# A change to a kernel

A Trainium2 kernel in raw Bass. Each change is traced through the code before it is run; then its result is given, and at the end why.

## The inputs

The reference program's inputs, by name, type and shape:

~~~text
x: float32 [64, 128, 256]
ctx_1024: float32 [64, 128, 256]
L0_xattn_Wq: float32 [256, 16]
L0_xattn_bq: float32 [16]
L0_xattn_Wout: float32 [256, 256]
L0_xattn_bout: float32 [256]
L0_ffn_w_gate: float32 [704, 256]
L0_ffn_w_up: float32 [704, 256]
L0_ffn_w_down: float32 [256, 704]
~~~

## The kernel

This version passes the check below. Parts that the changes do not touch are left out, as marked.

~~~python
from contextlib import ExitStack
import concourse.bass as bass
from concourse import mybir
ALU = mybir.AluOpType
ACT = mybir.ActivationFunctionType
AX = mybir.AxisListType
RMAX = bass.bass_isa.ReduceOp.max
F32 = mybir.dt.float32
F16 = mybir.dt.float16
BF16 = mybir.dt.bfloat16
U16 = mybir.dt.uint16
U32 = mybir.dt.uint32
P = 128
B, L, D = 64, 128, 256
DH = 16
HEADS = D // DH
FF = 704
K_TOP = 12
BLK = 16
NBX = D // BLK
NBH = FF // BLK
ROWS8 = L // HEADS
LN_EPS = 1e-5
KC = D // P
DCH = 2 * FF // P
LOCH = (FF + P - 1) // P
HALF = FF - (LOCH - 1) * P
UP = 1.0 + 2.0 ** -23
DOWN = 1.0 - 2.0 ** -23
SIXTH = UP / 6.0
TINY = 1e-12
EXP16, ONE16 = 0x7F80, 0x3F80
HALF16 = 0x0040
MAGIC16 = 6 * 128
X_SCALE = 2.0 ** 11
W_TILES = 8
STEPS_A = B // W_TILES
UNITS = W_TILES // 2
GU_CH = 2 * FF // P
SEGS = [(256 * c, 256 * min(2, GU_CH - c)) for c in range(0, GU_CH, 2)] + [(256 * GU_CH + FF * j, FF) for j in range(2)]
WCOLS = 256 * GU_CH + 2 * FF
K_H, K_X, K_S, K_W = 13, 12, 3, 7
def need(eng, sem, count):
    if not isinstance(count, int) or count > 0:
        eng.wait_ge(sem, count)
def high_half(ap):
    return ap.bitcast(U16).rearrange("p (n two) -> p n two", two=2)[:, :, 1]
def build(nc, x, ctx, wq, bq, wout, bout, w_gate, w_up, w_down, out):
    es = ExitStack()
    with es:
        def sb(name, shape, dt=F32):
            return es.enter_context(nc.sbuf_tensor(name, shape, dt))
        def sem(name):
            return es.enter_context(nc.semaphore(name))
        g_dram = nc.dram_tensor("g_scratch", [P, 2 * P], F32, kind="Internal").ap()
        w_dram = nc.dram_tensor("w_scratch", [P, 2 * P], F32, kind="Internal").ap()
        a_dram = nc.dram_tensor("a_scratch", [B * ROWS8, D], F32, kind="Internal").ap()
        xs = sb("xs", [P, B, D])
        ident = sb("ident", [P, P])
        ident16 = sb("ident16", [P, P], F16)
# ... lines 61 to 70 left out
        dT_hi = sb("dT_hi", [P, DCH, D], F16)
        dT_lo = sb("dT_lo", [P, LOCH, D], F16)
        w_raw = sb("w_raw", [P, WCOLS])
# ... lines 74 to 82 left out
        inv_out = sb("inv_out", [P, 1])
        h_fac = sb("h_fac", [P, 2])
        h_tmp = sb("h_tmp", [P, 2])
# ... lines 86 to 108 left out
        attn = sb("attn", [P, 2, D])
        s_bst = sb("s_bst", [P, 2, 6])
        s_mv = sb("s_mv", [P, 2, 2])
        s_ve = sb("s_ve", [P, 2, 1])
        s_r = sb("s_r", [P, 2, 1])
        s_nmr = sb("s_nmr", [P, 2, 1])
        xn = sb("xn", [P, 2, D])
        y_x = sb("y_x", [P, 2, D])
        x_bm = sb("x_bm", [P, 2, 6, NBX])
        x_sh = sb("x_sh", [P, 2, NBX], BF16)
        x_sl = sb("x_sl", [P, 2, NBX], F16)
        xq = sb("xq", [P, 2, 2, D], F16)
        xqT = sb("xqT", [P, 2, 4, P], F16)
        sil = w_raw[:, 0:2 * FF].rearrange("p (a n) -> p a n", a=2)
        hb = sb("hb", [P, 2, FF])
        y_h = sb("y_h", [P, 2, FF])
        h_bm = sb("h_bm", [P, 2, 6, NBH])
        h_sh = sb("h_sh", [P, 2, NBH], BF16)
        h_sl = sb("h_sl", [P, 2, NBH], F16)
        ctx16 = ctx_sb[:, :, :, :].rearrange("p a t d -> p (a t d)").bitcast(F16)
        hq = ctx16[:, 0:4 * FF].rearrange("p (a n) -> p a n", a=2)
        hqT = ctx16[:, 4 * FF:8 * FF].rearrange("p (a c n) -> p a c n", a=2, n=P)
        yo = sb("yo", [P, FF], U16)
        mg = sb("mg", [P, FF], U16)
        rt = sb("rt", [P, FF], BF16)
        qb = sb("qb", [P, FF], BF16)
        yo2 = sb("yo2", [P, D], U16)
        mg2 = sb("mg2", [P, D], U16)
        rt2 = sb("rt2", [P, D], BF16)
        qb2 = sb("qb2", [P, D], BF16)
        ob = sb("ob", [P, 2, D])
        ps = es.enter_context(nc.psum_tensor("ps", [P, 8, 512], F32))
        def bank(k):
            return ps[:, k, :]
        def bank16(k):
            return ps[:, k, :].bitcast(F16).rearrange("p (c n) -> p c n", n=P)
        s = {n: sem(n) for n in (
# ... lines 146 to 149 left out
            "st_steps", "pool_st", "xn_ready", "x_steps", "yx", "lox", "h_steps", "yh", "loh",
            "tb1", "tb2", "ev1", "ev2", "gate_done", "gu_done", "sil_done", "d_done", "f_done")}
        in_loaded = [s["in_loaded0"], s["in_loaded1"]]
        attn_loaded = [s["attn_loaded0"], s["attn_loaded1"]]
        stored = [s["stored0"], s["stored1"]]
        def pairs(eng, step, lo, hi, n0, n1):
            for i in range(lo, 2 * n0):
                step(i, i % 2)
            with eng.Fori(n0, n1) as n:
                step(n * 2, 0)
                step(n * 2 + 1, 1)
            for i in range(2 * n1, hi):
                step(i, i % 2)
        def on(i, lo, hi):
            return not isinstance(i, int) or lo <= i < hi
        def gu_out(p):
            return ps[:, 3 * p:3 * p + 3, :].rearrange("p k n -> p (k n)")
        FILLS = []
# ... lines 168 to 175 left out
        def evacuate_weights(eng, which):
            for f, (kind, part, a, b) in enumerate(FILLS):
# ... lines 178 to 186 left out
                else:
                    dst = (dT_hi if part == 0 else dT_lo)[:, a:a + b, :]
                    eng.activation(dst.rearrange("p c n -> p (c n)"),
                                   src.rearrange("p c n -> p (c n)")[:, 0:b * D], ACT.Copy)
                eng.drain().then_inc(s["w_ev"], 1)
        LOOP_A = (1, STEPS_A // 2)
        LOOP_B = (2, 30)
        block = es.enter_context(nc.Block())
        @block.sync
        def _(sp):
# ... lines 197 to 235 left out
            def step(i, p):
                if on(i, -4, 60):
                    a = i + 4
                    need(sp, s["st_steps"], K_S * (a - 1) - K_S + 1)
                    row = a_dram[bass.ds(a * ROWS8, ROWS8), :]
                    src = bass.AP(a_dram.tensor, row.offset, [[0, HEADS], [D, ROWS8], [1, D]])
                    sp.dma_start(attn[:, p, :], src).then_inc(attn_loaded[p], 16)
                if on(i, 3, 67):
                    j = i - 3
                    sp.wait_ge(s["f_done"], j + 1)
                    sp.dma_start(out[bass.ds(j, 1)].rearrange("a l d -> (a l) d"), ob[:, (p + 1) % 2, :]
                                 ).then_inc(stored[(p + 1) % 2], 16)
            pairs(sp, step, -4, 67, *LOOP_B)
            sp.wait_ge(stored[0], 16 * (B // 2))
            sp.wait_ge(stored[1], 16 * (B // 2))
        @block.gpsimd
        def _(pool):
# ... lines 253 to 282 left out
            def rstd(mv, ve, r, nmr, width, done, base):
                pool.tensor_tensor(nmr, mv[..., 0], neg_one[:, 0:width], ALU.mult)
                pool.tensor_tensor(ve, mv[..., 1], eps_sb[:, 0:width], ALU.add).then_inc(done, 1)
                pool.wait_ge(done, base + 1)
                pool.tensor_tensor(r, ve, neg_half[:, 0:width], ALU.pow).then_inc(done, 1)
                pool.wait_ge(done, base + 2)
                pool.tensor_tensor(nmr, nmr, r, ALU.mult).then_inc(done, 1)
# ... lines 290 to 294 left out
            def keep_v(i, p):
                pool.wait_ge(s["qk_ev"], i + 1)
                pool.tensor_copy(v_all[:, bass.ds(i, 1), :], qk[:, p, 1:2, :]).then_inc(s["v_kept"], 1)
# ... lines 298 to 308 left out
            def step(i, p):
                o = (p + 1) % 2
                if on(i, 1, 65):
                    j = i - 1
                    pool.wait_ge(s["h_steps"], K_H * j + 4)
                    need(pool, s["h_steps"], K_H * (j - 2) + 8)
                    pool.tensor_tensor(y_h[:, o, :].rearrange("p (i b) -> p i b", i=BLK),
                                       hb[:, o, :].rearrange("p (i b) -> p i b", i=BLK),
                                       h_bm[:, o, 2:3, :].broadcast_to([P, BLK, NBH]), ALU.mult).then_inc(s["yh"], 1)
                if on(i, -3, 61):
                    a = i + 3
                    pool.wait_ge(s["st_steps"], K_S * (a + 1))
                    need(pool, s["xn_ready"], a - 1)
                    rstd(s_mv[:, o:o + 1], s_ve[:, o], s_r[:, o], s_nmr[:, o], 1, s["pool_st"], a * 3)
                if on(i, -2, 62):
                    a = i + 2
                    pool.wait_ge(s["x_steps"], K_X * a + 3)
                    pool.tensor_tensor(y_x[:, p, :].rearrange("p (i b) -> p i b", i=BLK),
                                       xn[:, p, :].rearrange("p (b i) -> p i b", i=BLK),
                                       x_bm[:, p, 2:3, :].broadcast_to([P, BLK, NBX]), ALU.mult).then_inc(s["yx"], 1)
                if on(i, 1, 65):
                    j = i - 1
                    pool.wait_ge(s["h_steps"], K_H * j + 12)
                    need(pool, s["tb2"], i + 1)
                    pool.tensor_tensor(hq[:, o, FF:2 * FF].rearrange("p (i b) -> p i b", i=BLK),
                                       qb[:, :].rearrange("p (i b) -> p i b", i=BLK),
                                       h_sl[:, o:o + 1, :].broadcast_to([P, BLK, NBH]), ALU.mult).then_inc(s["loh"], 1)
                if on(i, -2, 62):
                    a = i + 2
                    pool.wait_ge(s["x_steps"], K_X * a + 11)
                    need(pool, s["tb2"], a - 1)
                    pool.tensor_tensor(xq[:, p, 1, :].rearrange("p (i b) -> p i b", i=BLK),
                                       qb2[:, :].rearrange("p (i b) -> p i b", i=BLK),
                                       x_sl[:, p:p + 1, :].broadcast_to([P, BLK, NBX]), ALU.mult).then_inc(s["lox"], 1)
            pairs(pool, step, -4, 67, *LOOP_B)
        @block.scalar
        def _(act):
# ... lines 346 to 383 left out
            def step(i, p):
                o = (p + 1) % 2
                if on(i, 2, 66):
                    j = i - 2
                    act.wait_ge(s["tb1"], j + 1)
                    need(act, s["d_done"], j - 1)
                    act.activation(hqT[:, p, 0:8, :], bank16(6)[:, 0:8, :], ACT.Copy).then_inc(s["ev1"], 1)
                if on(i, -1, 66):
                    act.wait_ge(s["tb2"], i + 2)
                    if on(i, 2, 66):
                        act.activation(hqT[:, p, 8:DCH, :], bank16(6)[:, 0:3, :], ACT.Copy)
                    if on(i, -1, 63):
                        need(act, s["gu_done"], i)
                        act.activation(xqT[:, o, :, :], bank16(6)[:, 4:8, :], ACT.Copy)
                    act.drain().then_inc(s["ev2"], 1)
                if on(i, -3, 61):
                    a = i + 3
                    act.wait_ge(s["pool_st"], 3 * (a + 1))
                    need(act, s["yx"], a - 1)
                    act.activation(xn[:, o:o + 1, :], xs[:, bass.ds(a, 1), :], ACT.Identity,
                                   scale=s_r[:, o, 0:1], bias=s_nmr[:, o, 0:1]).then_inc(s["xn_ready"], 1)
                if on(i, 0, 64):
                    act.wait_ge(s["gate_done"], i + 1)
                    need(act, s["h_steps"], K_H * (i - 2) + 1)
                    act.activation(sil[:, p, :], gu_out(p)[:, 0:FF], ACT.Silu,
                                   scale=inv_gu[:, 0:1]).then_inc(s["sil_done"], 1)
            pairs(act, step, -4, 67, *LOOP_B)
        @block.tensor
        def _(pe):
# ... lines 413 to 457 left out
            def add_g(i, first, final):
                pe.wait_ge(s["qkT_ev"], i + 1)
                pe.matmul(bank(7)[:, 0:P], qkT[:, 1, :], qkT[:, 0, :], start=first, stop=final).then_inc(s["g_done"], 1)
# ... lines 461 to 506 left out
            def gu_bank(i, p, k):
                n0, n1 = 512 * k, min(512 * (k + 1), 2 * FF)
                dst = gu_out(p)[:, n0:n1]
                for c in range(KC):
                    pe.matmul(dst, xqT[:, p, c, :], guT[0][:, c, n0:n1], start=(c == 0), stop=False)
                    pe.matmul(dst, xqT[:, p, c, :], guT[1][:, c, n0:n1], start=False, stop=False)
                    last = pe.matmul(dst, xqT[:, p, KC + c, :], guT[0][:, c, n0:n1], start=False, stop=(c == KC - 1))
                return last
            def step(i, p):
                o = (p + 1) % 2
                if on(i, 2, 66):
                    j = i - 2
                    pe.wait_ge(s["loh"], j + 1)
                    pe.wait_ge(s["h_steps"], K_H * (j + 1))
                    pe.wait_ge(s["ev2"], i + 1)
                    for k in range(8):
                        last = pe.transpose(bank16(6)[:, k, :], hq[:, p, k * P:(k + 1) * P], ident16[:, :])
                    last.then_inc(s["tb1"], 1)
                if on(i, 0, 64):
                    pe.wait_ge(s["ev2"], i + 1)
                    need(pe, s["h_steps"], K_H * (i - 2) + 1)
                    gu_bank(i, p, 0)
                if on(i, -1, 66):
                    if on(i, 2, 66):
                        pe.wait_ge(s["ev1"], i - 1)
                        for k in range(8, DCH):
                            last = pe.transpose(bank16(6)[:, k - 8, :], hq[:, p, k * P:(k + 1) * P], ident16[:, :])
                    else:
                        need(pe, s["ev2"], i + 1)
                    if on(i, -1, 63):
                        a = i + 1
                        pe.wait_ge(s["lox"], a + 1)
                        pe.wait_ge(s["x_steps"], K_X * (a + 1))
                        for k in range(4):
                            last = pe.transpose(bank16(6)[:, 4 + k, :], xq[:, o, k // 2, (k % 2) * P:(k % 2 + 1) * P],
                                                ident16[:, :])
                    last.then_inc(s["tb2"], 1)
                if on(i, 0, 64):
                    gu_bank(i, p, 1).then_inc(s["gate_done"], 1)
                    gu_bank(i, p, 2).then_inc(s["gu_done"], 1)
                if on(i, 2, 66):
                    j = i - 2
                    pe.wait_ge(s["ev2"], i + 2)
                    need(pe, s["f_done"], j)
                    for c in range(DCH):
                        last = pe.matmul(bank(7)[:, 0:D], hqT[:, p, c, :], dT_hi[:, c, :], start=(c == 0),
                                         stop=(c == DCH - 1))
                        if c < LOCH - 1:
                            pe.matmul(bank(7)[:, 0:D], hqT[:, p, c, :], dT_lo[:, c, :], start=False, stop=False)
                        elif c == LOCH - 1:
                            pe.matmul(bank(7)[:, 0:D], hqT[0:HALF, p, c, :], dT_lo[0:HALF, c, :], start=False, stop=False)
                    last.then_inc(s["d_done"], 1)
            pe.wait_ge(s["t_steps"], 16)
            pe.wait_ge(s["w_ev"], len(FILLS))
            pairs(pe, step, -4, 67, *LOOP_B)
        @block.vector
        def _(dve):
# ... lines 564 to 575 left out
            dve.wait_ge(ws, 5)
            dve.tensor_scalar(w_inv[:, :], w_pow[:, :], 2.0 ** -50, 2.0 ** -13, ALU.max, ALU.mult).then_inc(ws, 1)
            dve.wait_ge(ws, 6)
            dve.reciprocal(w_fac[:, :], w_inv[:, :]).then_inc(ws, 1)
            def fp4(y, n, yo, mg, rt, q, sem_, at):
                dve.tensor_scalar(yo[:, 0:n], high_half(y), 1, None, ALU.bitwise_or).then_inc(sem_, 1)
                dve.wait_ge(sem_, at + 1)
                dve.tensor_scalar(mg[:, 0:n], yo[:, 0:n], EXP16, HALF16, ALU.bitwise_and, ALU.bitwise_or).then_inc(sem_, 1)
                dve.wait_ge(sem_, at + 2)
                dve.tensor_scalar(mg[:, 0:n], mg[:, 0:n], float(ONE16 | HALF16), float(MAGIC16), ALU.max,
                                  ALU.add).then_inc(sem_, 1)
                dve.wait_ge(sem_, at + 3)
                dve.tensor_tensor(rt[:, 0:n], yo[:, 0:n].bitcast(BF16), mg[:, 0:n].bitcast(BF16), ALU.add).then_inc(sem_, 1)
                dve.wait_ge(sem_, at + 4)
                return dve.tensor_tensor(q[:, 0:n], rt[:, 0:n], mg[:, 0:n].bitcast(BF16), ALU.subtract).then_inc(sem_, 1)
            base = 7
# ... lines 592 to 610 left out
            dve.tensor_scalar(inv_gu[:, :], w_inv[:, 0:1], 1.0 / X_SCALE, None, ALU.mult)
            dve.tensor_scalar(h_tmp[:, 0:1], w_fac[:, 0:1], w_fac[:, 0:1], 2.0 ** (-5 - 26), ALU.mult, ALU.mult).then_inc(ws, 1)
            dve.tensor_scalar(h_tmp[:, 1:2], w_inv[:, 0:1], w_inv[:, 0:1], 2.0 ** (5 + 26), ALU.mult, ALU.mult).then_inc(ws, 1)
            dve.wait_ge(ws, wend + 2)
            dve.tensor_scalar(h_fac[:, 0:1], h_tmp[:, 0:1], SIXTH * DOWN, None, ALU.mult)
            dve.tensor_scalar(h_fac[:, 1:2], h_tmp[:, 0:1], TINY, None, ALU.mult)
            dve.tensor_scalar(inv_out[:, :], w_inv[:, 1:2], h_tmp[:, 1:2], None, ALU.mult).then_inc(ws, 1)
            def stats_a(i, p, t0, t1):
                if t0 == 0:
# ... lines 620 to 689 left out
            for g in range(4):
                dve.wait_ge(s["t_pe"], 3 + g + (1 if g % 2 == 0 else 0))
                dve.tensor_tensor(a_sb[:, g, :], bank(6 + g // 2)[:, (g % 2) * D:(g % 2 + 1) * D], bout_bc[:, :],
                                  ALU.add).then_inc(ts, 1)
            def step(i, p):
                o = (p + 1) % 2
                hs, xst, st = s["h_steps"], s["x_steps"], s["st_steps"]
                blocks = "p (i b) -> p i b"
                if on(i, 1, 65):
                    j = i - 1
                    h0 = K_H * j
# ... lines 701 to 703 left out
                    dve.scalar_tensor_tensor(out=hb[:, o, :], in0=gu_out(o)[:, FF:2 * FF], scalar=inv_gu[:, 0:1],
                                             in1=sil[:, o, :], op0=ALU.mult, op1=ALU.mult).then_inc(hs, 1)
                    dve.wait_ge(hs, h0 + 1)
                    dve.tensor_reduce(h_bm[:, o, 0, :], hb[:, o, :].rearrange("p (i b) -> p b i", i=BLK), AX.X, ALU.max,
                                      apply_absolute_value=True).then_inc(hs, 1)
                    dve.wait_ge(hs, h0 + 2)
                    dve.tensor_scalar(h_bm[:, o, 1, :], h_bm[:, o, 0, :], SIXTH, TINY, ALU.mult, ALU.max).then_inc(hs, 1)
                    dve.wait_ge(hs, h0 + 3)
                    dve.reciprocal(h_bm[:, o, 2, :], h_bm[:, o, 1, :]).then_inc(hs, 1)
                if on(i, 3, 67):
                    j = i - 3
                    dve.wait_ge(s["d_done"], j + 1)
                    stored_before = 8 * (j - o) if not isinstance(i, int) else 16 * (j // 2)
                    need(dve, stored[o], stored_before)
                    dve.scalar_tensor_tensor(out=ob[:, o:o + 1, :], in0=bank(7)[:, 0:D].unsqueeze(1), scalar=inv_out[:, 0:1],
                                             in1=xs[:, bass.ds(j, 1), :], op0=ALU.mult, op1=ALU.add).then_inc(s["f_done"], 1)
                if on(i, -3, 61):
                    a = i + 3
                    s0 = K_S * a
                    dve.wait_ge(attn_loaded[o], 16 * (a // 2 + 1) if isinstance(i, int) else 8 * (a - o) + 16)
                    dve.tensor_tensor(xs[:, bass.ds(a, 1), :], xs[:, bass.ds(a, 1), :], attn[:, o:o + 1, :],
                                      ALU.add).then_inc(st, 1)
                    dve.wait_ge(st, s0 + 1)
                    dve.nop(nofuse=True)
                    dve.bn_stats(s_bst[:, o, :], xs[:, bass.ds(a, 1), :].rearrange("p a n -> p (a n)")).then_inc(st, 1)
                    dve.wait_ge(st, s0 + 2)
                    need(dve, s["pool_st"], 3 * (a - 1))
                    dve.nop(nofuse=True)
                    dve.bn_aggr(s_mv[:, o, :], s_bst[:, o, :]).then_inc(st, 1)
                if on(i, -2, 62):
                    a = i + 2
                    x0 = K_X * a
                    dve.wait_ge(s["xn_ready"], a + 1)
                    dve.tensor_reduce(x_bm[:, p, 0, :], xn[:, p, :].rearrange("p (b i) -> p b i", i=BLK), AX.X, ALU.max,
                                      apply_absolute_value=True).then_inc(xst, 1)
                    dve.wait_ge(xst, x0 + 1)
                    need(dve, s["yx"], a - 1)
                    dve.tensor_scalar(x_bm[:, p, 1, :], x_bm[:, p, 0, :], SIXTH, TINY, ALU.mult, ALU.max).then_inc(xst, 1)
                    dve.wait_ge(xst, x0 + 2)
                    dve.reciprocal(x_bm[:, p, 2, :], x_bm[:, p, 1, :]).then_inc(xst, 1)
                if on(i, 1, 65):
                    j = i - 1
                    h0 = K_H * j
                    dve.tensor_scalar(h_bm[:, o, 3, :], h_bm[:, o, 0, :], h_fac[:, 0:1], h_fac[:, 1:2], ALU.mult,
                                      ALU.max).then_inc(hs, 1)
                    dve.wait_ge(hs, h0 + 5)
                    dve.tensor_copy(h_sh[:, o, :], h_bm[:, o, 3, :]).then_inc(hs, 1)
                    dve.wait_ge(hs, h0 + 6)
                    need(dve, s["loh"], j - 1)
                    dve.tensor_tensor(h_sl[:, o, :], h_bm[:, o, 3, :], h_sh[:, o, :], ALU.subtract).then_inc(hs, 1)
                    dve.wait_ge(s["yh"], j + 1)
                    need(dve, s["loh"], j)
                    fp4(y_h[:, o, :], FF, yo, mg, rt, qb, hs, h0 + 7)
                    dve.wait_ge(hs, h0 + 12)
                    need(dve, s["tb2"], i + 1)
                    dve.tensor_tensor(hq[:, o, 0:FF].rearrange(blocks, i=BLK), qb[:, :].rearrange(blocks, i=BLK),
                                      h_sh[:, o:o + 1, :].broadcast_to([P, BLK, NBH]), ALU.mult).then_inc(hs, 1)
                if on(i, -2, 62):
                    a = i + 2
                    x0 = K_X * a
                    dve.tensor_scalar(x_bm[:, p, 3, :], x_bm[:, p, 1, :], X_SCALE * DOWN, None, ALU.mult).then_inc(xst, 1)
                    dve.wait_ge(xst, x0 + 4)
                    dve.tensor_copy(x_sh[:, p, :], x_bm[:, p, 3, :]).then_inc(xst, 1)
                    dve.wait_ge(xst, x0 + 5)
                    need(dve, s["lox"], a - 1)
                    dve.tensor_tensor(x_sl[:, p, :], x_bm[:, p, 3, :], x_sh[:, p, :], ALU.subtract).then_inc(xst, 1)
                    dve.wait_ge(s["yx"], a + 1)
                    need(dve, s["lox"], a)
                    fp4(y_x[:, p, :], D, yo2, mg2, rt2, qb2, xst, x0 + 6)
                    dve.wait_ge(xst, x0 + 11)
                    need(dve, s["tb2"], a - 1)
                    dve.tensor_tensor(xq[:, p, 0, :].rearrange(blocks, i=BLK), qb2[:, :].rearrange(blocks, i=BLK),
                                      x_sh[:, p:p + 1, :].broadcast_to([P, BLK, NBX]), ALU.mult).then_inc(xst, 1)
            pairs(dve, step, -4, 67, *LOOP_B)
_INS = ['x', 'ctx_1024', 'L0_xattn_Wq', 'L0_xattn_bq', 'L0_xattn_Wout', 'L0_xattn_bout', 'L0_ffn_w_gate',
        'L0_ffn_w_up', 'L0_ffn_w_down']
def kernel(**inputs):
# ... lines 781 to 786 left out
    for name in _INS:
        a = _np.ascontiguousarray(inputs[name])
        arrays[f"in_{name}_dram"] = a
        args.append(nc.dram_tensor(f"in_{name}_dram", a.shape, _mybir.dt.from_np(a.dtype), kind="ExternalInput").ap())
    args.append(nc.dram_tensor("out_0_dram", (B, L, D), _mybir.dt.float32, kind="ExternalOutput").ap())
# ... lines 792 to 795 left out
~~~

## The check

Each version is built for the chip and then run in the instruction-level simulator with its race detector on. The run must end, and the outputs must be finite and agree with the reference within bounds. A version can fail by a data race, a semaphore race, a deadlock, NaN or inf, wrong values, a read of memory that it has not written, or a refusal by the build. The simulator fills memory that was never written with NaN and refuses most reads of bytes that still belong to an earlier tile.

## Change 1, to the kernel above

~~~diff
--- before.py
+++ after.py
@@ -39,7 +39,8 @@
 GU_CH = 2 * FF // P
 SEGS = [(256 * c, 256 * min(2, GU_CH - c)) for c in range(0, GU_CH, 2)] + [(256 * GU_CH + FF * j, FF) for j in range(2)]
 WCOLS = 256 * GU_CH + 2 * FF
-K_H, K_X, K_S, K_W = 13, 12, 3, 7
+K_H, K_X, K_Q, K_S, K_W = 4, 3, 6, 2, 7
+FIRST, END = -6, 68
 def need(eng, sem, count):
     if not isinstance(count, int) or count > 0:
         eng.wait_ge(sem, count)
@@ -81,7 +82,7 @@
         w_fac = sb("w_fac", [P, 2])
         inv_gu = sb("inv_gu", [P, 1])
         inv_out = sb("inv_out", [P, 1])
-        h_fac = sb("h_fac", [P, 2])
+        h_fac = sb("h_fac", [P, 1])
         h_tmp = sb("h_tmp", [P, 2])
         ctx_sb = sb("ctx_sb", [P, 2, W_TILES, D])
         a_bst = sb("a_bst", [P, 2, W_TILES, 6])
@@ -136,6 +137,7 @@
         mg2 = sb("mg2", [P, D], U16)
         rt2 = sb("rt2", [P, D], BF16)
         qb2 = sb("qb2", [P, D], BF16)
+        of = w_raw[:, 2 * FF:2 * FF + 2 * D].rearrange("p (a n) -> p a n", a=2)
         ob = sb("ob", [P, 2, D])
         ps = es.enter_context(nc.psum_tensor("ps", [P, 8, 512], F32))
         def bank(k):
@@ -147,7 +149,8 @@
             "stored0", "stored1", "consts", "w_steps", "w_pool", "w_lo", "w_hi", "w_tr", "w_ev",
             "stats", "pool_a", "xn_a", "trx", "trc", "evx", "evc", "proj", "qk_ev", "qk_tr", "qkT_ev", "v_kept",
             "g_done", "g_ev", "g_io", "t_steps", "t_pe", "t_exp", "t_io", "a_io",
-            "st_steps", "pool_st", "xn_ready", "x_steps", "yx", "lox", "h_steps", "yh", "loh",
+            "x1_done", "st_steps", "pool_st", "xn_ready", "x_steps", "x_sc", "x_sl", "yx", "x4_steps", "lox",
+            "h_steps", "h_sc", "h_sl", "yh", "h4_steps", "loh", "o_ev",
             "tb1", "tb2", "ev1", "ev2", "gate_done", "gu_done", "sil_done", "d_done", "f_done")}
         in_loaded = [s["in_loaded0"], s["in_loaded1"]]
         attn_loaded = [s["attn_loaded0"], s["attn_loaded1"]]
@@ -190,7 +193,7 @@
                                    src.rearrange("p c n -> p (c n)")[:, 0:b * D], ACT.Copy)
                 eng.drain().then_inc(s["w_ev"], 1)
         LOOP_A = (1, STEPS_A // 2)
-        LOOP_B = (2, 30)
+        LOOP_B = (3, 29)
         block = es.enter_context(nc.Block())
         @block.sync
         def _(sp):
@@ -234,18 +237,18 @@
             sp.dma_start(a_dram.rearrange("(g p) n -> p g n", p=P), a_sb[:, :, :]).then_inc(s["a_io"], 16)
             sp.wait_ge(s["a_io"], 16)
             def step(i, p):
-                if on(i, -4, 60):
-                    a = i + 4
-                    need(sp, s["st_steps"], K_S * (a - 1) - K_S + 1)
+                if on(i, -6, 58):
+                    a = i + 6
+                    need(sp, s["x1_done"], a - 1)
                     row = a_dram[bass.ds(a * ROWS8, ROWS8), :]
                     src = bass.AP(a_dram.tensor, row.offset, [[0, HEADS], [D, ROWS8], [1, D]])
                     sp.dma_start(attn[:, p, :], src).then_inc(attn_loaded[p], 16)
-                if on(i, 3, 67):
-                    j = i - 3
+                if on(i, 4, 68):
+                    j = i - 4
                     sp.wait_ge(s["f_done"], j + 1)
-                    sp.dma_start(out[bass.ds(j, 1)].rearrange("a l d -> (a l) d"), ob[:, (p + 1) % 2, :]
-                                 ).then_inc(stored[(p + 1) % 2], 16)
-            pairs(sp, step, -4, 67, *LOOP_B)
+                    sp.dma_start(out[bass.ds(j, 1)].rearrange("a l d -> (a l) d"), ob[:, p, :]
+                                 ).then_inc(stored[p], 16)
+            pairs(sp, step, FIRST, END, *LOOP_B)
             sp.wait_ge(stored[0], 16 * (B // 2))
             sp.wait_ge(stored[1], 16 * (B // 2))
         @block.gpsimd
@@ -308,39 +311,57 @@
             keep_v(STEPS_A - 1, 1)
             def step(i, p):
                 o = (p + 1) % 2
+                if on(i, -4, 60):
+                    a = i + 4
+                    pool.wait_ge(attn_loaded[p], 16 * (a // 2 + 1) if isinstance(a, int) else 8 * (a - p) + 16)
+                    pool.tensor_tensor(xs[:, bass.ds(a, 1), :], xs[:, bass.ds(a, 1), :], attn[:, p:p + 1, :],
+                                       ALU.add).then_inc(s["x1_done"], 1)
                 if on(i, 1, 65):
                     j = i - 1
-                    pool.wait_ge(s["h_steps"], K_H * j + 4)
-                    need(pool, s["h_steps"], K_H * (j - 2) + 8)
+                    pool.wait_ge(s["h_steps"], K_H * (j + 1))
+                    need(pool, s["h4_steps"], K_Q * (j - 2) + 1)
                     pool.tensor_tensor(y_h[:, o, :].rearrange("p (i b) -> p i b", i=BLK),
                                        hb[:, o, :].rearrange("p (i b) -> p i b", i=BLK),
                                        h_bm[:, o, 2:3, :].broadcast_to([P, BLK, NBH]), ALU.mult).then_inc(s["yh"], 1)
-                if on(i, -3, 61):
-                    a = i + 3
-                    pool.wait_ge(s["st_steps"], K_S * (a + 1))
-                    need(pool, s["xn_ready"], a - 1)
-                    rstd(s_mv[:, o:o + 1], s_ve[:, o], s_r[:, o], s_nmr[:, o], 1, s["pool_st"], a * 3)
                 if on(i, -2, 62):
                     a = i + 2
-                    pool.wait_ge(s["x_steps"], K_X * a + 3)
-                    pool.tensor_tensor(y_x[:, p, :].rearrange("p (i b) -> p i b", i=BLK),
-                                       xn[:, p, :].rearrange("p (b i) -> p i b", i=BLK),
-                                       x_bm[:, p, 2:3, :].broadcast_to([P, BLK, NBX]), ALU.mult).then_inc(s["yx"], 1)
-                if on(i, 1, 65):
-                    j = i - 1
-                    pool.wait_ge(s["h_steps"], K_H * j + 12)
-                    need(pool, s["tb2"], i + 1)
-                    pool.tensor_tensor(hq[:, o, FF:2 * FF].rearrange("p (i b) -> p i b", i=BLK),
-                                       qb[:, :].rearrange("p (i b) -> p i b", i=BLK),
-                                       h_sl[:, o:o + 1, :].broadcast_to([P, BLK, NBH]), ALU.mult).then_inc(s["loh"], 1)
-                if on(i, -2, 62):
-                    a = i + 2
-                    pool.wait_ge(s["x_steps"], K_X * a + 11)
+                    pool.wait_ge(s["x4_steps"], K_Q * a + 5)
                     need(pool, s["tb2"], a - 1)
                     pool.tensor_tensor(xq[:, p, 1, :].rearrange("p (i b) -> p i b", i=BLK),
                                        qb2[:, :].rearrange("p (i b) -> p i b", i=BLK),
                                        x_sl[:, p:p + 1, :].broadcast_to([P, BLK, NBX]), ALU.mult).then_inc(s["lox"], 1)
-            pairs(pool, step, -4, 67, *LOOP_B)
+                if on(i, 2, 66):
+                    j = i - 2
+                    pool.wait_ge(s["h4_steps"], K_Q * j + 5)
+                    need(pool, s["tb2"], j + 3)
+                    pool.tensor_tensor(hq[:, p, FF:2 * FF].rearrange("p (i b) -> p i b", i=BLK),
+                                       qb[:, :].rearrange("p (i b) -> p i b", i=BLK),
+                                       h_sl[:, p:p + 1, :].broadcast_to([P, BLK, NBH]), ALU.mult).then_inc(s["loh"], 1)
+                if on(i, 1, 65):
+                    j = i - 1
+                    pool.wait_ge(s["h_sc"], 2 * (j + 1))
+                    pool.tensor_tensor(h_sl[:, o, :], h_bm[:, o, 3, :], h_sh[:, o, :], ALU.subtract).then_inc(s["h_sl"], 1)
+                if on(i, -3, 61):
+                    a = i + 3
+                    pool.wait_ge(s["x_steps"], K_X * (a + 1))
+                    need(pool, s["x4_steps"], K_Q * (a - 2) + 1)
+                    pool.tensor_tensor(y_x[:, o, :].rearrange("p (i b) -> p i b", i=BLK),
+                                       xn[:, o, :].rearrange("p (b i) -> p i b", i=BLK),
+                                       x_bm[:, o, 2:3, :].broadcast_to([P, BLK, NBX]), ALU.mult).then_inc(s["yx"], 1)
+                    pool.wait_ge(s["x_sc"], 2 * (a + 1))
+                    pool.tensor_tensor(x_sl[:, o, :], x_bm[:, o, 3, :], x_sh[:, o, :], ALU.subtract).then_inc(s["x_sl"], 1)
+                if on(i, 4, 68):
+                    j = i - 4
+                    pool.wait_ge(s["o_ev"], j + 1)
+                    need(pool, stored[p], 8 * (j - p) if not isinstance(i, int) else 16 * (j // 2))
+                    pool.tensor_tensor(ob[:, p:p + 1, :], of[:, p:p + 1, :], xs[:, bass.ds(j, 1), :],
+                                       ALU.add).then_inc(s["f_done"], 1)
+                if on(i, -4, 60):
+                    a = i + 4
+                    pool.wait_ge(s["st_steps"], K_S * (a + 1))
+                    need(pool, s["xn_ready"], a - 1)
+                    rstd(s_mv[:, p:p + 1], s_ve[:, p], s_r[:, p], s_nmr[:, p], 1, s["pool_st"], a * 3)
+            pairs(pool, step, FIRST, END, *LOOP_B)
         @block.scalar
         def _(act):
             def w_hi(g):
@@ -383,31 +404,50 @@
             act.preload_act_table(ACT.Silu)
             def step(i, p):
                 o = (p + 1) % 2
-                if on(i, 2, 66):
-                    j = i - 2
+                if on(i, 3, 67):
+                    j = i - 3
                     act.wait_ge(s["tb1"], j + 1)
                     need(act, s["d_done"], j - 1)
-                    act.activation(hqT[:, p, 0:8, :], bank16(6)[:, 0:8, :], ACT.Copy).then_inc(s["ev1"], 1)
-                if on(i, -1, 66):
+                    act.activation(hqT[:, o, 0:8, :], bank16(6)[:, 0:8, :], ACT.Copy).then_inc(s["ev1"], 1)
+                if on(i, 4, 68):
+                    j = i - 4
+                    act.wait_ge(s["d_done"], j + 1)
+                    need(act, s["f_done"], j - 1)
+                    act.activation(of[:, p, :], bank(7)[:, 0:D], ACT.Copy, scale=inv_out[:, 0:1]).then_inc(s["o_ev"], 1)
+                if on(i, 1, 65):
+                    j = i - 1
+                    act.wait_ge(s["h_steps"], K_H * j + 3)
+                    need(act, s["h4_steps"], K_Q * (j - 1))
+                    need(act, s["h_sl"], j - 1)
+                    act.activation(h_bm[:, o, 3, :], h_bm[:, o, 1, :], ACT.Copy, scale=h_fac[:, 0:1]).then_inc(s["h_sc"], 1)
+                    act.activation(h_sh[:, o, :], h_bm[:, o, 1, :], ACT.Copy, scale=h_fac[:, 0:1]).then_inc(s["h_sc"], 1)
+                if on(i, -1, 67):
                     act.wait_ge(s["tb2"], i + 2)
-                    if on(i, 2, 66):
-                        act.activation(hqT[:, p, 8:DCH, :], bank16(6)[:, 0:3, :], ACT.Copy)
+                    if on(i, 3, 67):
+                        last = act.activation(hqT[:, o, 8:DCH, :], bank16(6)[:, 0:3, :], ACT.Copy)
                     if on(i, -1, 63):
                         need(act, s["gu_done"], i)
-                        act.activation(xqT[:, o, :, :], bank16(6)[:, 4:8, :], ACT.Copy)
-                    act.drain().then_inc(s["ev2"], 1)
-                if on(i, -3, 61):
-                    a = i + 3
-                    act.wait_ge(s["pool_st"], 3 * (a + 1))
-                    need(act, s["yx"], a - 1)
-                    act.activation(xn[:, o:o + 1, :], xs[:, bass.ds(a, 1), :], ACT.Identity,
-                                   scale=s_r[:, o, 0:1], bias=s_nmr[:, o, 0:1]).then_inc(s["xn_ready"], 1)
+                        last = act.activation(xqT[:, o, :, :], bank16(6)[:, 4:8, :], ACT.Copy)
+                    last.then_inc(s["ev2"], 1)
                 if on(i, 0, 64):
                     act.wait_ge(s["gate_done"], i + 1)
                     need(act, s["h_steps"], K_H * (i - 2) + 1)
                     act.activation(sil[:, p, :], gu_out(p)[:, 0:FF], ACT.Silu,
                                    scale=inv_gu[:, 0:1]).then_inc(s["sil_done"], 1)
-            pairs(act, step, -4, 67, *LOOP_B)
+                if on(i, -3, 61):
+                    a = i + 3
+                    act.wait_ge(s["x_steps"], K_X * a + 2)
+                    need(act, s["x4_steps"], K_Q * (a - 1))
+                    need(act, s["x_sl"], a - 1)
+                    act.activation(x_bm[:, o, 3, :], x_bm[:, o, 1, :], ACT.Copy, scale=X_SCALE * DOWN).then_inc(s["x_sc"], 1)
+                    act.activation(x_sh[:, o, :], x_bm[:, o, 1, :], ACT.Copy, scale=X_SCALE * DOWN).then_inc(s["x_sc"], 1)
+                if on(i, -4, 60):
+                    a = i + 4
+                    act.wait_ge(s["pool_st"], 3 * (a + 1))
+                    need(act, s["yx"], a - 1)
+                    act.activation(xn[:, p:p + 1, :], xs[:, bass.ds(a, 1), :], ACT.Identity,
+                                   scale=s_r[:, p, 0:1], bias=s_nmr[:, p, 0:1]).then_inc(s["xn_ready"], 1)
+            pairs(act, step, FIRST, END, *LOOP_B)
         @block.tensor
         def _(pe):
             pe.wait_ge(s["consts"], 6)
@@ -514,29 +554,29 @@
                 return last
             def step(i, p):
                 o = (p + 1) % 2
-                if on(i, 2, 66):
-                    j = i - 2
+                if on(i, 3, 67):
+                    j = i - 3
                     pe.wait_ge(s["loh"], j + 1)
-                    pe.wait_ge(s["h_steps"], K_H * (j + 1))
+                    pe.wait_ge(s["h4_steps"], K_Q * (j + 1))
                     pe.wait_ge(s["ev2"], i + 1)
                     for k in range(8):
-                        last = pe.transpose(bank16(6)[:, k, :], hq[:, p, k * P:(k + 1) * P], ident16[:, :])
+                        last = pe.transpose(bank16(6)[:, k, :], hq[:, o, k * P:(k + 1) * P], ident16[:, :])
                     last.then_inc(s["tb1"], 1)
                 if on(i, 0, 64):
                     pe.wait_ge(s["ev2"], i + 1)
                     need(pe, s["h_steps"], K_H * (i - 2) + 1)
                     gu_bank(i, p, 0)
-                if on(i, -1, 66):
-                    if on(i, 2, 66):
-                        pe.wait_ge(s["ev1"], i - 1)
+                if on(i, -1, 67):
+                    if on(i, 3, 67):
+                        pe.wait_ge(s["ev1"], i - 2)
                         for k in range(8, DCH):
-                            last = pe.transpose(bank16(6)[:, k - 8, :], hq[:, p, k * P:(k + 1) * P], ident16[:, :])
+                            last = pe.transpose(bank16(6)[:, k - 8, :], hq[:, o, k * P:(k + 1) * P], ident16[:, :])
                     else:
                         need(pe, s["ev2"], i + 1)
                     if on(i, -1, 63):
                         a = i + 1
                         pe.wait_ge(s["lox"], a + 1)
-                        pe.wait_ge(s["x_steps"], K_X * (a + 1))
+                        pe.wait_ge(s["x4_steps"], K_Q * (a + 1))
                         for k in range(4):
                             last = pe.transpose(bank16(6)[:, 4 + k, :], xq[:, o, k // 2, (k % 2) * P:(k % 2 + 1) * P],
                                                 ident16[:, :])
@@ -544,21 +584,21 @@
                 if on(i, 0, 64):
                     gu_bank(i, p, 1).then_inc(s["gate_done"], 1)
                     gu_bank(i, p, 2).then_inc(s["gu_done"], 1)
-                if on(i, 2, 66):
-                    j = i - 2
+                if on(i, 3, 67):
+                    j = i - 3
                     pe.wait_ge(s["ev2"], i + 2)
-                    need(pe, s["f_done"], j)
+                    need(pe, s["o_ev"], j)
                     for c in range(DCH):
-                        last = pe.matmul(bank(7)[:, 0:D], hqT[:, p, c, :], dT_hi[:, c, :], start=(c == 0),
+                        last = pe.matmul(bank(7)[:, 0:D], hqT[:, o, c, :], dT_hi[:, c, :], start=(c == 0),
                                          stop=(c == DCH - 1))
                         if c < LOCH - 1:
-                            pe.matmul(bank(7)[:, 0:D], hqT[:, p, c, :], dT_lo[:, c, :], start=False, stop=False)
+                            pe.matmul(bank(7)[:, 0:D], hqT[:, o, c, :], dT_lo[:, c, :], start=False, stop=False)
                         elif c == LOCH - 1:
-                            pe.matmul(bank(7)[:, 0:D], hqT[0:HALF, p, c, :], dT_lo[0:HALF, c, :], start=False, stop=False)
+                            pe.matmul(bank(7)[:, 0:D], hqT[0:HALF, o, c, :], dT_lo[0:HALF, c, :], start=False, stop=False)
                     last.then_inc(s["d_done"], 1)
             pe.wait_ge(s["t_steps"], 16)
             pe.wait_ge(s["w_ev"], len(FILLS))
-            pairs(pe, step, -4, 67, *LOOP_B)
+            pairs(pe, step, FIRST, END, *LOOP_B)
         @block.vector
         def _(dve):
             ws, n_gu = s["w_steps"], 256 * GU_CH // BLK
@@ -577,17 +617,22 @@
             dve.tensor_scalar(w_inv[:, :], w_pow[:, :], 2.0 ** -50, 2.0 ** -13, ALU.max, ALU.mult).then_inc(ws, 1)
             dve.wait_ge(ws, 6)
             dve.reciprocal(w_fac[:, :], w_inv[:, :]).then_inc(ws, 1)
+            def truncate(y, n, yo):
+                return dve.tensor_scalar(yo[:, 0:n], high_half(y), 1, None, ALU.bitwise_or)
+            def exponent(yo, n, mg):
+                return dve.tensor_scalar(mg[:, 0:n], yo[:, 0:n], EXP16, HALF16, ALU.bitwise_and, ALU.bitwise_or)
+            def magic(n, mg):
+                return dve.tensor_scalar(mg[:, 0:n], mg[:, 0:n], float(ONE16 | HALF16), float(MAGIC16), ALU.max, ALU.add)
             def fp4(y, n, yo, mg, rt, q, sem_, at):
-                dve.tensor_scalar(yo[:, 0:n], high_half(y), 1, None, ALU.bitwise_or).then_inc(sem_, 1)
+                truncate(y, n, yo).then_inc(sem_, 1)
                 dve.wait_ge(sem_, at + 1)
-                dve.tensor_scalar(mg[:, 0:n], yo[:, 0:n], EXP16, HALF16, ALU.bitwise_and, ALU.bitwise_or).then_inc(sem_, 1)
+                exponent(yo, n, mg).then_inc(sem_, 1)
                 dve.wait_ge(sem_, at + 2)
-                dve.tensor_scalar(mg[:, 0:n], mg[:, 0:n], float(ONE16 | HALF16), float(MAGIC16), ALU.max,
-                                  ALU.add).then_inc(sem_, 1)
+                magic(n, mg).then_inc(sem_, 1)
                 dve.wait_ge(sem_, at + 3)
                 dve.tensor_tensor(rt[:, 0:n], yo[:, 0:n].bitcast(BF16), mg[:, 0:n].bitcast(BF16), ALU.add).then_inc(sem_, 1)
                 dve.wait_ge(sem_, at + 4)
-                return dve.tensor_tensor(q[:, 0:n], rt[:, 0:n], mg[:, 0:n].bitcast(BF16), ALU.subtract).then_inc(sem_, 1)
+                dve.tensor_tensor(q[:, 0:n], rt[:, 0:n], mg[:, 0:n].bitcast(BF16), ALU.subtract).then_inc(sem_, 1)
             base = 7
             for g, (o, n) in enumerate(SEGS):
                 nb, b0 = n // BLK, o // BLK
@@ -612,8 +657,7 @@
             dve.tensor_scalar(h_tmp[:, 0:1], w_fac[:, 0:1], w_fac[:, 0:1], 2.0 ** (-5 - 26), ALU.mult, ALU.mult).then_inc(ws, 1)
             dve.tensor_scalar(h_tmp[:, 1:2], w_inv[:, 0:1], w_inv[:, 0:1], 2.0 ** (5 + 26), ALU.mult, ALU.mult).then_inc(ws, 1)
             dve.wait_ge(ws, wend + 2)
-            dve.tensor_scalar(h_fac[:, 0:1], h_tmp[:, 0:1], SIXTH * DOWN, None, ALU.mult)
-            dve.tensor_scalar(h_fac[:, 1:2], h_tmp[:, 0:1], TINY, None, ALU.mult)
+            dve.tensor_scalar(h_fac[:, 0:1], h_tmp[:, 0:1], DOWN, None, ALU.mult)
             dve.tensor_scalar(inv_out[:, :], w_inv[:, 1:2], h_tmp[:, 1:2], None, ALU.mult).then_inc(ws, 1)
             def stats_a(i, p, t0, t1):
                 if t0 == 0:
@@ -693,88 +737,97 @@
                                   ALU.add).then_inc(ts, 1)
             def step(i, p):
                 o = (p + 1) % 2
-                hs, xst, st = s["h_steps"], s["x_steps"], s["st_steps"]
+                hs, xst, h4, x4, st = s["h_steps"], s["x_steps"], s["h4_steps"], s["x4_steps"], s["st_steps"]
                 blocks = "p (i b) -> p i b"
-                if on(i, 1, 65):
-                    j = i - 1
-                    h0 = K_H * j
+                has_h, has_h4, has_x, has_x4, has_st = on(i, 1, 65), on(i, 2, 66), on(i, -3, 61), on(i, -2, 62), on(i, -4, 60)
+                j, h0 = i - 1, K_H * (i - 1)
+                j4, g0 = i - 2, K_Q * (i - 2)
+                a, x0 = i + 3, K_X * (i + 3)
+                a4, y0 = i + 2, K_Q * (i + 2)
+                b, s0 = i + 4, K_S * (i + 4)
+                if has_h:
                     dve.wait_ge(s["sil_done"], j + 1)
                     dve.wait_ge(s["gu_done"], j + 1)
                     need(dve, s["yh"], j - 1)
                     dve.scalar_tensor_tensor(out=hb[:, o, :], in0=gu_out(o)[:, FF:2 * FF], scalar=inv_gu[:, 0:1],
                                              in1=sil[:, o, :], op0=ALU.mult, op1=ALU.mult).then_inc(hs, 1)
+                if has_x4:
+                    dve.wait_ge(s["yx"], a4 + 1)
+                    truncate(y_x[:, p, :], D, yo2).then_inc(x4, 1)
+                if has_h:
                     dve.wait_ge(hs, h0 + 1)
                     dve.tensor_reduce(h_bm[:, o, 0, :], hb[:, o, :].rearrange("p (i b) -> p b i", i=BLK), AX.X, ALU.max,
                                       apply_absolute_value=True).then_inc(hs, 1)
+                if has_x4:
+                    dve.wait_ge(x4, y0 + 1)
+                    exponent(yo2, D, mg2).then_inc(x4, 1)
+                if has_h:
                     dve.wait_ge(hs, h0 + 2)
+                    need(dve, s["h_sc"], 2 * (j - 1))
                     dve.tensor_scalar(h_bm[:, o, 1, :], h_bm[:, o, 0, :], SIXTH, TINY, ALU.mult, ALU.max).then_inc(hs, 1)
+                if has_x4:
+                    dve.wait_ge(x4, y0 + 2)
+                    magic(D, mg2).then_inc(x4, 1)
+                if has_h:
                     dve.wait_ge(hs, h0 + 3)
                     dve.reciprocal(h_bm[:, o, 2, :], h_bm[:, o, 1, :]).then_inc(hs, 1)
-                if on(i, 3, 67):
-                    j = i - 3
-                    dve.wait_ge(s["d_done"], j + 1)
-                    stored_before = 8 * (j - o) if not isinstance(i, int) else 16 * (j // 2)
-                    need(dve, stored[o], stored_before)
-                    dve.scalar_tensor_tensor(out=ob[:, o:o + 1, :], in0=bank(7)[:, 0:D].unsqueeze(1), scalar=inv_out[:, 0:1],
-                                             in1=xs[:, bass.ds(j, 1), :], op0=ALU.mult, op1=ALU.add).then_inc(s["f_done"], 1)
-                if on(i, -3, 61):
-                    a = i + 3
-                    s0 = K_S * a
-                    dve.wait_ge(attn_loaded[o], 16 * (a // 2 + 1) if isinstance(i, int) else 8 * (a - o) + 16)
-                    dve.tensor_tensor(xs[:, bass.ds(a, 1), :], xs[:, bass.ds(a, 1), :], attn[:, o:o + 1, :],
-                                      ALU.add).then_inc(st, 1)
-                    dve.wait_ge(st, s0 + 1)
-                    dve.nop(nofuse=True)
-                    dve.bn_stats(s_bst[:, o, :], xs[:, bass.ds(a, 1), :].rearrange("p a n -> p (a n)")).then_inc(st, 1)
-                    dve.wait_ge(st, s0 + 2)
-                    need(dve, s["pool_st"], 3 * (a - 1))
-                    dve.nop(nofuse=True)
-                    dve.bn_aggr(s_mv[:, o, :], s_bst[:, o, :]).then_inc(st, 1)
-                if on(i, -2, 62):
-                    a = i + 2
-                    x0 = K_X * a
+                if has_x4:
+                    dve.wait_ge(x4, y0 + 3)
+                    dve.tensor_tensor(rt2[:, :], yo2[:, :].bitcast(BF16), mg2[:, :].bitcast(BF16), ALU.add).then_inc(x4, 1)
+                if has_h4:
+                    dve.wait_ge(s["yh"], j4 + 1)
+                    truncate(y_h[:, p, :], FF, yo).then_inc(h4, 1)
+                if has_x4:
+                    dve.wait_ge(x4, y0 + 4)
+                    need(dve, s["lox"], a4)
+                    dve.tensor_tensor(qb2[:, :], rt2[:, :], mg2[:, :].bitcast(BF16), ALU.subtract).then_inc(x4, 1)
+                if has_h4:
+                    dve.wait_ge(h4, g0 + 1)
+                    exponent(yo, FF, mg).then_inc(h4, 1)
+                if has_x4:
+                    dve.wait_ge(x4, y0 + 5)
+                    dve.wait_ge(s["x_sc"], 2 * (a4 + 1))
+                    need(dve, s["tb2"], a4 - 1)
+                    dve.tensor_tensor(xq[:, p, 0, :].rearrange(blocks, i=BLK), qb2[:, :].rearrange(blocks, i=BLK),
+                                      x_sh[:, p:p + 1, :].broadcast_to([P, BLK, NBX]), ALU.mult).then_inc(x4, 1)
+                if has_h4:
+                    dve.wait_ge(h4, g0 + 2)
+                    magic(FF, mg).then_inc(h4, 1)
+                if has_x:
                     dve.wait_ge(s["xn_ready"], a + 1)
-                    dve.tensor_reduce(x_bm[:, p, 0, :], xn[:, p, :].rearrange("p (b i) -> p b i", i=BLK), AX.X, ALU.max,
+                    dve.tensor_reduce(x_bm[:, o, 0, :], xn[:, o, :].rearrange("p (b i) -> p b i", i=BLK), AX.X, ALU.max,
                                       apply_absolute_value=True).then_inc(xst, 1)
+                if has_h4:
+                    dve.wait_ge(h4, g0 + 3)
+                    dve.tensor_tensor(rt[:, :], yo[:, :].bitcast(BF16), mg[:, :].bitcast(BF16), ALU.add).then_inc(h4, 1)
+                if has_x:
                     dve.wait_ge(xst, x0 + 1)
                     need(dve, s["yx"], a - 1)
-                    dve.tensor_scalar(x_bm[:, p, 1, :], x_bm[:, p, 0, :], SIXTH, TINY, ALU.mult, ALU.max).then_inc(xst, 1)
+                    need(dve, s["x_sc"], 2 * (a - 1))
+                    dve.tensor_scalar(x_bm[:, o, 1, :], x_bm[:, o, 0, :], SIXTH, TINY, ALU.mult, ALU.max).then_inc(xst, 1)
+                if has_h4:
+                    dve.wait_ge(h4, g0 + 4)
+                    need(dve, s["loh"], j4)
+                    dve.tensor_tensor(qb[:, :], rt[:, :], mg[:, :].bitcast(BF16), ALU.subtract).then_inc(h4, 1)
+                if has_x:
                     dve.wait_ge(xst, x0 + 2)
-                    dve.reciprocal(x_bm[:, p, 2, :], x_bm[:, p, 1, :]).then_inc(xst, 1)
-                if on(i, 1, 65):
-                    j = i - 1
-                    h0 = K_H * j
-                    dve.tensor_scalar(h_bm[:, o, 3, :], h_bm[:, o, 0, :], h_fac[:, 0:1], h_fac[:, 1:2], ALU.mult,
-                                      ALU.max).then_inc(hs, 1)
-                    dve.wait_ge(hs, h0 + 5)
-                    dve.tensor_copy(h_sh[:, o, :], h_bm[:, o, 3, :]).then_inc(hs, 1)
-                    dve.wait_ge(hs, h0 + 6)
-                    need(dve, s["loh"], j - 1)
-                    dve.tensor_tensor(h_sl[:, o, :], h_bm[:, o, 3, :], h_sh[:, o, :], ALU.subtract).then_inc(hs, 1)
-                    dve.wait_ge(s["yh"], j + 1)
-                    need(dve, s["loh"], j)
-                    fp4(y_h[:, o, :], FF, yo, mg, rt, qb, hs, h0 + 7)
-                    dve.wait_ge(hs, h0 + 12)
-                    need(dve, s["tb2"], i + 1)
-                    dve.tensor_tensor(hq[:, o, 0:FF].rearrange(blocks, i=BLK), qb[:, :].rearrange(blocks, i=BLK),
-                                      h_sh[:, o:o + 1, :].broadcast_to([P, BLK, NBH]), ALU.mult).then_inc(hs, 1)
-                if on(i, -2, 62):
-                    a = i + 2
-                    x0 = K_X * a
-                    dve.tensor_scalar(x_bm[:, p, 3, :], x_bm[:, p, 1, :], X_SCALE * DOWN, None, ALU.mult).then_inc(xst, 1)
-                    dve.wait_ge(xst, x0 + 4)
-                    dve.tensor_copy(x_sh[:, p, :], x_bm[:, p, 3, :]).then_inc(xst, 1)
-                    dve.wait_ge(xst, x0 + 5)
-                    need(dve, s["lox"], a - 1)
-                    dve.tensor_tensor(x_sl[:, p, :], x_bm[:, p, 3, :], x_sh[:, p, :], ALU.subtract).then_inc(xst, 1)
-                    dve.wait_ge(s["yx"], a + 1)
-                    need(dve, s["lox"], a)
-                    fp4(y_x[:, p, :], D, yo2, mg2, rt2, qb2, xst, x0 + 6)
-                    dve.wait_ge(xst, x0 + 11)
-                    need(dve, s["tb2"], a - 1)
-                    dve.tensor_tensor(xq[:, p, 0, :].rearrange(blocks, i=BLK), qb2[:, :].rearrange(blocks, i=BLK),
-                                      x_sh[:, p:p + 1, :].broadcast_to([P, BLK, NBX]), ALU.mult).then_inc(xst, 1)
-            pairs(dve, step, -4, 67, *LOOP_B)
+                    dve.reciprocal(x_bm[:, o, 2, :], x_bm[:, o, 1, :]).then_inc(xst, 1)
+                if has_st:
+                    dve.wait_ge(s["x1_done"], b + 1)
+                    dve.nop(nofuse=True)
+                    dve.bn_stats(s_bst[:, p, :], xs[:, bass.ds(b, 1), :].rearrange("p a n -> p (a n)")).then_inc(st, 1)
+                if has_h4:
+                    dve.wait_ge(h4, g0 + 5)
+                    dve.wait_ge(s["h_sc"], 2 * (j4 + 1))
+                    need(dve, s["tb2"], j4 + 3)
+                    dve.tensor_tensor(hq[:, p, 0:FF].rearrange(blocks, i=BLK), qb[:, :].rearrange(blocks, i=BLK),
+                                      h_sh[:, p:p + 1, :].broadcast_to([P, BLK, NBH]), ALU.mult).then_inc(h4, 1)
+                if has_st:
+                    dve.wait_ge(st, s0 + 1)
+                    need(dve, s["pool_st"], 3 * (b - 1))
+                    dve.nop(nofuse=True)
+                    dve.bn_aggr(s_mv[:, p, :], s_bst[:, p, :]).then_inc(st, 1)
+            pairs(dve, step, FIRST, END, *LOOP_B)
 _INS = ['x', 'ctx_1024', 'L0_xattn_Wq', 'L0_xattn_bq', 'L0_xattn_Wout', 'L0_xattn_bout', 'L0_ffn_w_gate',
         'L0_ffn_w_up', 'L0_ffn_w_down']
 def kernel(**inputs):
~~~

### Trace

1. Hunks in order.
 - Constants: K_H=4, K_X=3, new K_Q=6, K_S=2, FIRST=-6, END=68.
 - `h_fac` becomes [P,1]. New `of` is a view of w_raw columns 1408..1919. New semaphores: x1_done, x_sc, x_sl, x4_steps, h_sc, h_sl, h4_steps, o_ev.
 - LOOP_B=(3,29). SP: attn load moves to i+6, store to i-4.
 - Pool: gains the residual add into xs, the h_sl and x_sl subtracts, and the final `ob` add; rstd moves to i+4.
 - Act: gains `of`, the h_sc and x_sc copies; the drain before ev2 is removed.
 - PE: the down stage moves to i-3.
 - DVE: fp4 is split, two chains are interleaved, K_Q counts 5+1.

2. Loop ranges. `pairs` runs i=-6..5 statically, Fori n=3..28 gives i=6..57, then 58..67. In the dynamic part every `on` must be true for 6..57: the narrowest are (-6,58), ending at 57, and (4,68), starting at 4. All hold. On the dynamic path `need` always waits, with counts such as x1_done ≥ a-1, positive.

3. Counts per step. DVE hs: hb, reduce, scale, reciprocal = 4 = K_H. xst: 3 = K_X. x4: truncate, exponent, magic, rt, qb2, xq = 6 = K_Q. h4 likewise. st: bn_stats, bn_aggr = 2. Waits: h0+1..3, y0+1..5, g0+1..5, s0+1 match. The prologue weights use `fp4`, whose return is dropped; does a caller use it? The printed callers, now removed, ignored it; lines 592-610 are left out and unchanged, and a use of the return there would break. Not decidable from the print.

4. attn slots. SP loads a=i+6 into attn[p], p=a%2, after x1_done ≥ a-1, meaning adds 0..a-2 are done. Pool at a=i+4 waits attn_loaded[p] ≥ 16*(a//2+1); dynamic 8*(a-p)+16 is equal. Load a+2 on the same semaphore is issued only after x1_done ≥ a+1, which follows the Pool's wait. Ordered.

5. Residual xs. Pool writes xs[a]; DVE bn_stats waits x1_done ≥ b+1. Act's xn reads xs[a] after pool_st ≥ 3(a+1), downstream of st_steps. Pool's final add reads xs[j], its own older write; Q7 partitions are the same in both instructions, and o_ev[j] is a long chain from x1_done[j]. Closed.

6. stats. bn_stats at b writes s_bst[p]; its reader bn_aggr at b-2 is complete, for DVE waited st ≥ 2(b-1)+1 at step b-1, which includes aggr b-2. bn_aggr writes s_mv[p] after pool_st ≥ 3(b-1): rstd b-2 done. Pool rstd needs xn_ready ≥ a-1, so xn a-2 has read s_r, s_nmr. Closed.

7. xn. Act writes xn[p] for a after yx ≥ a-1, i.e. y_x a-2 done; the DVE reduce a-2 precedes yx through x_steps. Closed.

8. x block scales. DVE x_bm row 0 at a: prior reader is scale a-2, waited inside step a-2 (xst ≥ x0+2). Row 1 at a needs yx ≥ a-1 and x_sc ≥ 2(a-1): Act copies through a-2 done, reciprocal a-2 done by yx. Row 2: Pool y_x a-2 done by yx. Row 3, Act at a: reader Pool x_sl a-2, `need(x_sl, a-1)`. x_sh: readers Pool x_sl a-2 and DVE xq a-2, x4_steps ≥ 6(a-1) covers xq of a-2. x_sl buffer, Pool at a: reader Pool lox a-2. Pool program order: step i does lox for a=i+2 before x_sl for a=i+3, hence lox a-2 is two steps earlier; partitions match per core. Does the race detector need a semaphore? Pool waits x_sc ≥ 2(a+1); Act's x_sc a followed x4_steps ≥ 6(a-1), not lox. lox a-2 completes before qb2 of a-1 (`need lox, a4`), and Pool waited x4 ≥ 6(a-1)+5 in the same step for lox of a-1. So lox a-2 is ordered before.
 The read of x_sl by lox a: Pool wrote it one step earlier, at i with a=i+3. No wait on s["x_sl"] by Pool itself. Is a path present? Pool waits x4_steps ≥ 6a+5, which comes from DVE qb2. DVE qb2 needs yx and lox, not x_sl. Act waits x_sl ≥ a-1 only, so at a+1 it waits for x_sl[a-1]... x_sl ≥ (a+1)-1 = a means subtracts 0..a-1. So x_sl a itself need not be seen before lox a. This is same-engine RAW on Pool.

9. Does same-engine order close it? The Trainium skill's GPSIMD page says a core starts instruction N+1 when its share of N ends, and the hazard is reading partitions a different core wrote. Both subtracts and products are elementwise over 128 partitions, so core k reads what core k wrote. Does the passing code show how such pairs are treated? `rstd` writes nmr, then ve, then r, with waits on `done` before ve is read; base+2 orders r before the last product. That waits for ve→r explicitly (r reads ve), yet nmr is also covered by it, in-order. The author waits for Pool RAW there. Between x_sl a and lox a stand ob, bn rstd, then next step's x1 add and y_h. Those rstd waits: `pool.wait_ge(done, base + 1)` waits on ve's own completion, issued after x_sl. ve's increment follows x_sl in a queue described as strict FIFO; completion per core keeps order, and an instruction completes when all cores are done, so ve's completion implies x_sl's. At i=57..60 rstd exists while a=i+3 ≤ 63, i ≤ 60; rstd runs for i<60. At i=60 the x_sl of a=63 has no rstd after it, and the lox at i=61 waits x4_steps ≥ 6·63+5. Likewise Pool's h_sl at j=i-1 read at step i+1, with later rstd in steady state; for i ≥ 60 no rstd.

10. Other paths for the tail. h_sl j=61 at i=62 is read at i=63 (lox h). Between: ob j=58, y_h j=62 with wait h_steps ≥ 4·63. Could that path contain h_sl 61? Act at j=62 (i=63) waits h_sl ≥ 61, i.e. 0..60 only. ob j=58 at i=62 comes after h_sl in Pool order; its f_done=59 is waited by Act's `of` j=60 (needs f_done ≥ 59) at i=64. DVE needs yh ≥ j4+1: yh of j=61 was issued in step 62 before h_sl. So at i=63, lox h j=61 waits h4 ≥ 6·61+5, no path through h_sl. y_h j=62 was issued after h_sl 61 on Pool at i=63 but its yh is not awaited before lox. So no semaphore orders h_sl 61 to lox 61; only the Pool queue does. The engine processes the instruction per core in order and same partitions, so data is safe by that page. Whether a detector asks for more is a rule of the tool not printed; the removed DVE code waited for each RAW on its own engine, but on DVE the skill states such reads can be stale; on Pool it states only the cross-core case.

11. Act same-engine cases. `h_bm` row 3 and h_sh both read row 1: no RAW. x_sh is written as BF16 from the scaled fp32; row 3 is the same value, so sl = value - round. Copy with a scale multiplies; values agree. h scale: before max(h0*SIXTH*DOWN*f, TINY*f); now max(h0*SIXTH, TINY)*DOWN*f, equal to rounding. inv_out is untouched, and waits on ws precede; Act reading inv_out and h_fac: written before the DVE loop, and sem chains through h_steps 3 and DVE's queue. h_fac's write has no inc, but inv_out's later inc follows; Act reaches it via later increments.

12. ev2 without drain: Act's hqT write then xqT with `last.then_inc`. Act is strict FIFO, and the last activation's completion follows the earlier one's. PE reads hqT[8:] after ev2 ≥ i+2. Range (-1,67): at i=63..66 the first branch sets last, at -1..2 the second. ev2 count at step i is i+2. tb2 count equals i+2. ev1 in PE: `i-2` = j+1. Closed.

13. bank 6. PE tb1 transposes at i wait ev2 ≥ i+1: both evacuations of i-1 done. gu_bank banks 3p..3p+2: needs h_steps ≥ 4(i-2)+1, hb i-2 done, sil earlier. bank 7: matmul needs o_ev ≥ j. Closed. hqT[o], Act at j needs d_done ≥ j-1. hq[p] in DVE and Pool: need tb2 ≥ j+3; tb2 count at PE step for j-2 (i=j+1) is j+3. Closed.

14. `of` slot: Act needs f_done ≥ j-1, ob add j-2 done. The weight region w_raw columns 1408+ : last weight readers precede; sil already uses 0..1407 with the same precedent, and `of` first writes after d_done 1, beyond w_ev, all weights evacuated. ob: Pool waits stored[p] ≥ 8(j-p) = 16(j//2). SP stores p=j%2. Closed. Legality: Pool sees SBUF only; `of` from PSUM is by Act.

15. Act→sil: sil[p] needs h_steps ≥ 4(i-2)+1. yo/mg chains: yo h j written by truncate at j; rt j-1's read of yo was waited by g0+4, mg's by q wait g0+5. yo2 likewise. y_h[o], Pool: h4 ≥ 6(j-2)+1. hb needs yh ≥ j-1. h_bm row 1 in DVE needs h_sc ≥ 2(j-1); row 2's reader y_h j-2 by yh. Row 0 likewise. Closed.

16. Deadlock, step i. Act order: hqT, of j=i-4, h_sc j=i-1, ev2, sil, x_sc, xn. h_sc(i-1) needs h_steps 3 of DVE step i, which needs sil(i-1), Act step i-1; and x4 truncate needs yx(i+2), Pool step i-1. Act's h4 ≥ 6(j-1): DVE step i's h4 for j-2=i-3, done at step i-1. DVE xn_ready i+4 is Act step i-1. DVE tb2 ≥ i+1 is PE step i-1. PE tb1 needs h4 and loh of i-3: DVE/Pool step i-1. Pool lox a=i+2 needs DVE x4 in step i; y_x needs x_steps in step i; rstd needs st. DVE qb needs loh ≥ i-2, Pool step i-1. DVE x1_done i+5 is Pool step i start. Pool o_ev i-3: Act step i, from d_done j=i-4, PE step i-1. No cycle.

17. Forecast: no certain fault. The riskiest access is Pool's read of `h_sl` after its own subtract in the tail without a wait; it is closed by the per-core FIFO on matching partitions. A pass is the likelier result, with a data race the main alternative.

Verdict before the run: it passes the check (chance of passing: 70 in 100).

### Result

The version failed with a data race.

~~~text
RaceCondition: Single-core race (core 0)
READ(x_sl) without proper synchronization with prior op WRITE(x_sl) which is Pool instruction #815, but this READ is only synchronized with Pool instructions through #814.
Prior Instruction I-790 :  PL TensorTensor wait:S[x_sc]>=128 out=[dt.float16@x_sl_set+16:[[32, 128], [1, 16]]] in=[dt.float32@x_bm_set+144:[[192, 128], [1, 16]], dt.bfloat16@x_sh_set+16:[[32, 128], [1, 16]]] op=AluOpType.subtract  update:S[x_sl]++1
Current Instruction I-799 :  PL TensorTensor wait:S[tb2]>=62 out=[dt.float16@xq_set+768:[[1024, 128], [1, 256]]] in=[dt.bfloat16@qb2_set:[[256, 128], [1, 256]], dt.float16@x_sl_set+16:[[32, 128], [0, 16], [1, 16]]] op=AluOpType.mult  update:S[lox]++1
~~~

## Trying a fix

Steps 8 and 9 found it, then trusted Pool order: `x_sc>=128` is the subtract of a=63, instruction #815, and `tb2>=62` the product reading it, ordered only through #814. Pool needs its own `x_sl` wait; step 10's `h_sl` read needs the same.

~~~diff
--- before.py
+++ after.py
@@ -327,4 +327,5 @@
                     a = i + 2
                     pool.wait_ge(s["x4_steps"], K_Q * a + 5)
+                    pool.wait_ge(s["x_sl"], a + 1)
                     need(pool, s["tb2"], a - 1)
                     pool.tensor_tensor(xq[:, p, 1, :].rearrange("p (i b) -> p i b", i=BLK),
@@ -334,4 +335,5 @@
                     j = i - 2
                     pool.wait_ge(s["h4_steps"], K_Q * j + 5)
+                    pool.wait_ge(s["h_sl"], j + 1)
                     need(pool, s["tb2"], j + 3)
                     pool.tensor_tensor(hq[:, p, FF:2 * FF].rearrange("p (i b) -> p i b", i=BLK),
~~~

Each new wait counts its own subtract, issued one Pool step earlier: at step i, `x_sl` reaches i+3 = a+1 and `h_sl` reaches i-1 = j+1. The next increment of either comes later in Pool's own order, so neither a deadlock nor a semaphore race follows. No storage is added. The race stopped the run at step 61, so steps 61 to 67 and the output values remain unproved; the recounted tail waits look complete. Chance of passing: 88 in 100.

The patched version passed the check.

The run confirms that the two waits order each Pool subtract before the product that reads it, through step 67 and with agreeing outputs; the patched version was not run on a chip. The patch removes the race that the check reports and keeps the subtracts on Pool; on a chip it likely changes no result, because each core reads only what it wrote itself. It gives up only a Pool core's freedom to start the product before every core has finished the subtract. The patch was not run without the `h_sl` wait, so the need for that wait rests on the recount. No other printed place shows the slip.

## Why change 1 failed

The deciding rule comes from the message: Pool queue order alone does not count as synchronization. Before the change the subtracts ran on DVE, and Pool's `pool.wait_ge(s["x_steps"], K_X * a + 11)` and `pool.wait_ge(s["h_steps"], K_H * j + 12)` reached past them.

On a chip only the checker likely objects (not run). Both instructions cover 128 partitions from the same start, so each core reads its own writes; the Trainium skill's GPSIMD page describes stale reads across different cores. Also, `ob` and `y_h` instructions lie between.

The trace in hindsight. Steps 9 and 10 found the pair and the trip: "At i=60 the x_sl of a=63 has no rstd after it". Step 10 left the detector's rule open. The error is in step 17, which took an argument about the chip as closing the pair, while the check asks for a semaphore path: "closed by the per-core FIFO on matching partitions".

The printed code pointed the other way. `rstd` places `pool.wait_ge(done, base + 1)` between writing `ve` and reading it, on the same partitions of the same engine. Also `s["x_sl"]` and `s["h_sl"]` were incremented by Pool but waited on only by Act.

Step 8 has a slip that does not matter here: `lox` a-2 runs one step before `x_sl` a (steps a-4 and a-3), not "two steps earlier", and the order it claims still holds. Step 9's "At i=57..60 rstd exists" is wrong for i=60, as the rest of that step says. `h_sl` j=59 precedes the `y_x` of a=63, so the wait of the `lox` at i=61 covers it; by recount the uncovered ones are j=60 to 63. The patched version waits for all of them.

To carry over. When a producer moves onto its consumer's engine, look for a wait that reaches the producer's own increment or that of a later compute instruction on that engine, and rerun the tail trips where a neighbouring block that supplied it by accident has stopped. For this check, same-partition order on Pool does not replace that wait.
